# A change to a kernel

A Trainium2 kernel in raw Bass. Each change is traced through the code before it is run; then its result is given, and at the end why.

## The inputs

From the reference program:

~~~python
kernel_name = 'mk_flamingo_gated_d1_seqx_r4_48e99e'
~~~

The reference program's inputs, by name, type and shape:

~~~text
x: float32 [4, 1024, 256]
ctx_1024: float32 [4, 77, 256]
_lenS2: int32 [4]
g_xattn: float32 [1]
g_ffn: float32 [1]
L0_xattn_W: float32 [256, 256]
L0_xattn_b: float32 [256]
L0_ffn_router_w: float32 [8, 256]
L0_ffn_w_gate: float32 [8, 512, 256]
L0_ffn_w_up: float32 [8, 512, 256]
L0_ffn_w_down: float32 [8, 256, 512]
~~~

## The kernel

This version passes the check below. Parts that the changes do not touch are left out, as marked.

~~~python
import concourse.bass as bass
from concourse import mybir
from contextlib import ExitStack
F32 = mybir.dt.float32
F32R = mybir.dt.float32r
BF16 = mybir.dt.bfloat16
I32 = mybir.dt.int32
U32 = mybir.dt.uint32
ALU = mybir.AluOpType
ACT = mybir.ActivationFunctionType
AX = mybir.AxisListType
P = 128
BATCH, SEQ, D = 4, 1024, 256
CTX = 77
NE, HID, TOPK = 8, 512, 2
N = BATCH * SEQ
DC, HC = D // P, HID // P
G = 4
GROUPS = N // (G * P)
HALF = GROUPS // 2
NT = N // P
QT = SEQ // P
KR = 96
OW = D + NE
EPS = 1e-5
MASKED = -float(2 ** 100)
REGION = N + P
TILES = (TOPK * N - NE) // P + NE
SPARE = TILES - TOPK * N // P
ROW = D + 1 + NE
TOK, CW = D, D + 1
XR = 8
TURNS = (TILES - 2) // XR
DOWN = 2 * HID
HALVES, HW = DC, DOWN + HC // DC * D
CUTS = 4
PIECE = HALVES * HW // CUTS
EARLY = 6
def moe_flamingo(nc, x, xT, ctx_rows, ctxT, lens, g_x, g_f, w_rows, wT, b_row, b_col, router, weights, out):
    sorted_rows = nc.dram_tensor("sorted_rows", (NE * REGION + SPARE * P, ROW), F32, kind="Internal").ap()
    es = ExitStack()
    with es:
        def sb(name, shape, dt=F32, stack=es):
            return stack.enter_context(nc.sbuf_tensor(name, shape, dt))
        def pb(name, shape, stack):
            return stack.enter_context(nc.psum_tensor(name, shape, F32))
        def sem(name):
            return es.enter_context(nc.semaphore(name))
# ... lines 49 to 55 left out
        lo = ExitStack()
        raw = [sb(f"raw{h}", [P, NE, HW], F32, lo) for h in range(HALVES)]
        lo.close()
        w_low = [sb(f"w_low{h}", [P, NE * HW], F32R) for h in range(HALVES)]
        w_high0 = sb("w_high0", [P, NE * HW], F32R)
        a = ExitStack()
        xg = sb("xg", [P, 2, G, D], F32, a)
        x2 = sb("x2", [P, 2, G, D], F32, a)
        xTg = sb("xTg", [P, 2, DC, G * P], F32, a)
        pay = sb("pay", [P, 2, G, ROW], F32, a)
        kr = sb("kr", [KR, BATCH, D], F32, a)
        krT = sb("krT", [P, BATCH, DC, KR], F32, a)
        ctxT_sb = sb("ctxT_sb", [P, DC, BATCH * CTX], F32, a)
        w_sb = sb("w_sb", [P, DC, D], F32, a)
# ... lines 70 to 88 left out
        st1 = sb("st1", [P, G, 6], F32, a)
        mv1 = sb("mv1", [P, G, 2], F32, a)
        sm = sb("sm", [P, 2, G, CTX], F32, a)
        mx = sb("mx", [P, G], F32, a)
        ve = sb("ve", [P, 2, 2 * G], F32, a)
# ... lines 94 to 98 left out
        rt = sb("rt", [P, 2, 2 * G], F32, a)
        nb = sb("nb", [P, 2, G], F32, a)
        sr = sb("sr", [P, 2, G, NE], F32, a)
        ex = sb("ex", [P, 2, G, CTX], F32, a)
        rs = sb("rs", [P, 2, G], F32, a)
        eT = sb("eT", [CTX, G * P], F32, a)
        rg = sb("rg", [P, G], F32, a)
        rgt = sb("rgt", [P, G], F32, a)
# ... lines 107 to 109 left out
        st2 = sb("st2", [P, G, 6], F32, a)
# ... lines 111 to 132 left out
        J = sb("J", [1, TILES], F32, a)
# ... lines 134 to 142 left out
        before = sb("before", [1, TILES], F32, a)
        rel = sb("rel", [1, TILES], F32, a)
        rel128 = sb("rel128", [1, TILES], F32, a)
        S = pb("S", [P, 2, 512], a)
        ET = pb("ET", [P, 512], a)
        R = pb("R", [P, 512], a)
        O = pb("O", [P, G, 512], a)
# ... lines 150 to 156 left out
        XT = pb("XT", [P, 2, 512], es)
        GT = pb("GT", [P, 512], es)
        UP = pb("UP", [P, 512], es)
        HT = pb("HT", [P, 512], es)
        Y = pb("Y", [P, 2, 512], es)
# ... lines 162 to 177 left out
        var_ready = sem("var_ready")
        ln_ready = sem("ln_ready")
        rsqrt_ready = sem("rsqrt_ready")
# ... lines 181 to 185 left out
        expT_copied = sem("expT_copied")
        attn_ready = sem("attn_ready")
        attn_used = sem("attn_used")
        bias2_ready = sem("bias2_ready")
        rows_normed = sem("rows_normed")
# ... lines 191 to 214 left out
        passed_sp = sem("passed_sp")
        passed_pool = sem("passed_pool")
        passed_dve = sem("passed_dve")
        x_loaded = [sem(f"x_loaded{i}") for i in range(2)]
        xT_loaded = [sem(f"xT_loaded{i}") for i in range(2)]
        x2_stored = [sem(f"x2_stored{i}") for i in range(2)]
        scattered = [sem(f"scattered{i}") for i in range(2)]
        tile_loaded = [sem(f"tile_loaded{i}") for i in range(XR)]
        SCATTERED0 = 16 * TOPK * G
        X2_STORED0 = 16
        Y_READY0 = 2
        Y_ADDED0 = 16 * 2
        SMALL = 16 * (BATCH + 9)
        STEPS = 26
        def turns(eng, turn):
            with eng.Fori(0, HALF - 1) as i:
                turn(2 * i, 0, i, 2)
                turn(2 * i + 1, 1, i, 2)
            turn(GROUPS - 2, 0, HALF - 1, 1)
            turn(GROUPS - 1, 1, HALF - 1, 0)
        block = es.enter_context(nc.Block())
        @block.sync
        def _(sp):
            x_v = x.rearrange("(n p) d -> p n d", p=P)
            out_v = out[0:N, :].rearrange("(n p) d -> p n d", p=P)
            xT_v = xT.rearrange("(c p) n -> p c n", p=P)
            def load_x(g, r):
                sp.dma_start(xg[:, r], x_v[:, bass.ds(g * G, G), :]).then_inc(x_loaded[r], 16)
            def load_xT(g, r):
                sp.dma_start(xTg[:, r], xT_v[:, :, bass.ds(g * (G * P), G * P)]).then_inc(xT_loaded[r], 16)
            def load_weights(e, done):
                for h in range(HALVES):
                    sp.dma_start(raw[h][:, bass.ds(e, 1), :].rearrange("p e n -> p (e n)"),
                                 weights[bass.ds(e, 1), :, h].rearrange("e p n -> p (e n)")).then_inc(done, 16)
            def small(dst, src):
                sp.dma_start(dst, src).then_inc(small_loaded, 16)
            sp.sem_inc(x2_stored[0], X2_STORED0)
            sp.sem_inc(x2_stored[1], X2_STORED0)
            sp.wait_ge(kr_zeroed, 1)
            small(kr[0:CTX, :, :], ctx_rows.rearrange("b k d -> k b d"))
            for b in range(BATCH):
                small(kr[CTX:CTX + NE, b, :], router)
            small(graw[:, 0:1], g_x.to_broadcast([P, 1]))
            small(graw[:, 1:2], g_f.to_broadcast([P, 1]))
            small(lens_i[:], lens.to_broadcast([P, BATCH]))
            small(w_sb[:], w_rows.rearrange("(c p) d -> p c d", p=P))
            small(bcol[:], b_col)
            small(ctxT_sb[:], ctxT.rearrange("(c p) k -> p c k", p=P))
            small(wT_sb[:, :, 0:D], wT.rearrange("(c p) d -> p c d", p=P))
            small(brow[0:1, 0:D], b_row)
            for g in range(2):
                load_x(g, g)
                load_xT(g, g)
            def turn(k, r, i, behind):
                if behind > 1:
                    sp.wait_ge(scores_ready, k + 1)
                    load_xT(k + 2, r)
                sp.wait_ge(attn_used, k + 1)
                sp.dma_start(out_v[:, bass.ds(k * G, G), :], x2[:, r]).then_inc(x2_stored[r], 16)
                if behind > 1:
                    load_x(k + 2, r)
                    load_weights(k, raw_loaded)
            turns(sp, turn)
            for e in range(EARLY, NE):
                load_weights(e, raw_late)
            sp.wait_ge(tables_ready, 1)
            for e in range(NE):
                at = sp.value_load(pad_row[0:1, e:e + 1], min_val=0, max_val=NE * REGION - P)
                sp.dma_start(sorted_rows[bass.ds(at, P), :], pad_tile[:]).then_inc(pads_written, 16)
            sp.wait_ge(pads_written, 16 * NE)
            for r in range(2):
                sp.wait_ge(scattered[r], SCATTERED0 + 16 * TOPK * G * HALF)
                sp.wait_ge(x2_stored[r], 16 * HALF + X2_STORED0)
            sp.wait_ge(y_added, Y_ADDED0)
            def load_tile(j, s):
                at = sp.value_load(tile_row[0:1, bass.ds(j, 1)], min_val=0,
                                   max_val=NE * REGION + (SPARE - 1) * P)
                sp.dma_start(xt[:, s], sorted_rows[bass.ds(at, P), :]).then_inc(tile_loaded[s], 16)
            for s in range(XR):
                load_tile(s, s)
            with sp.Fori(1, TILES // XR) as i:
                for s in range(XR):
                    sp.wait_ge(y_added, 16 * (XR * i + s - XR + 1) + Y_ADDED0)
                    load_tile(XR * i + s, s)
            for j in range(TILES // XR * XR, TILES):
                sp.wait_ge(y_added, 16 * (j - XR + 1) + Y_ADDED0)
                load_tile(j, j % XR)
            sp.wait_ge(y_added, 16 * TILES + Y_ADDED0)
        @block.gpsimd
        def _(pool):
            nc.gpsimd.memset(ident[:], 1.0)
            nc.gpsimd.memset(tri[:], 1.0)
            nc.gpsimd.memset(ones[:], 1.0)
            nc.gpsimd.memset(pad_tile[:], 0.0)
            nc.gpsimd.memset(one8[:], 1.0).then_inc(pool_consts, 1)
            pool.wait_ge(pool_consts, 1)
            nc.gpsimd.affine_select(out=ident[:], in_=ident[:], pattern=[[-1, P]], compare_op=ALU.is_equal,
                                    fill=0.0, base=0, channel_multiplier=1)
            nc.gpsimd.affine_select(out=tri[:], in_=tri[:], pattern=[[1, P]], compare_op=ALU.is_gt,
                                    fill=0.0, base=0, channel_multiplier=-1)
            for ramp, step, count, by_partition in ((kpos, 1, CTX, 0), (qpos, P, QT, 1), (iota_e, 1, NE, 0),
                                                    (region, REGION, NE, 0), (J, 1, TILES, 0), (tok, P, NT, 1),
                                                    (need, CUTS, NE, 0)):
                nc.gpsimd.iota(ramp[:], [[step, count]], base=2 if ramp is need else 0,
                               channel_multiplier=by_partition,
                               allow_small_or_imprecise_dtypes=True).then_inc(pool_consts, 1)
            nc.gpsimd.iota(pad_tile[:, TOK:TOK + 1].bitcast(I32), [[1, 1]], base=N,
                           channel_multiplier=1).then_inc(pads_ready, 1)
            pool.wait_ge(pads_ready, 1)
            spare = sorted_rows[NE * REGION:, :].rearrange("(k p) c -> p k c", p=P)
            for r, tiles in enumerate(((0, SPARE // 2), (SPARE // 2, SPARE))):
                count = tiles[1] - tiles[0]
                nc.gpsimd.dma_start(spare[:, tiles[0]:tiles[1], :],
                                    pad_tile[:].unsqueeze(1).to_broadcast([P, count, ROW])
                                    ).then_inc(scattered[r], SCATTERED0)
            nc.gpsimd.dma_start(out[N:N + P, :], pad_tile[:, 0:D]).then_inc(y_added, Y_ADDED0)
            def turn(k, r, i, behind):
                pool.wait_ge(rows_normed, k + 1)
                pool.wait_ge(slots_ready, k + 1)
                pool.sem_inc(passed_pool)
                for t in range(G):
                    for e in range(TOPK):
                        nc.gpsimd.indirect_dma_start(
                            out=sorted_rows,
                            out_offset=bass.IndirectOffsetOnAxis(ap=slot[:, r, e, t:t + 1], axis=0),
                            in_=pay[:, r, t, :], in_offset=None).then_inc(scattered[r], 16)
            turns(pool, turn)
            def add(j, s):
                pool.wait_ge(y_ready, j + 1 + Y_READY0)
                pool.wait_ge(y_added, 16 * j + Y_ADDED0)
                pool.sem_inc(passed_pool)
                nc.gpsimd.indirect_dma_start(
                    out=out, out_offset=bass.IndirectOffsetOnAxis(ap=xt[:, s, TOK:TOK + 1].bitcast(I32), axis=0),
                    in_=y[:, s % 2, :], in_offset=None, compute_op=ALU.add).then_inc(y_added, 16)
            with pool.Fori(0, TILES // XR) as i:
                for s in range(XR):
                    add(XR * i + s, s)
            for j in range(TILES // XR * XR, TILES):
                add(j, j % XR)
        @block.scalar
        def _(act):
            act.sem_inc(y_ready, Y_READY0)
            act.wait_ge(small_loaded, SMALL)
            nc.scalar.activation(gates[:], graw[:], ACT.Tanh).then_inc(gates_ready, 1)
            nc.scalar.preload_act_table_set("natural_log_exp_and_others")
            for b in range(BATCH):
                act.wait_ge(krT_ready, b + 1)
                nc.scalar.copy(krT[:, b], O[:, b, 0:DC * KR].rearrange("p (c k) -> p c k", c=DC)).then_inc(krT_copied, 1)
            act.wait_ge(wr_ready, 1)
            nc.scalar.copy(brow[0:1, D:OW], R[0:1, 0:NE])
            nc.scalar.copy(wT_sb[:, :, D:OW], ET[:, 0:DC * NE].rearrange("p (c k) -> p c k", c=DC)).then_inc(wr_copied, 1)
            for b in range(BATCH):
                act.wait_ge(vw_ready, b + 1)
                nc.scalar.copy(vw[:, b], O[0:CTX, b, 0:OW]).then_inc(vw_copied, 1)
            def inverse_sqrt(k, r):
                act.wait_ge(var_ready, k + 2)
                nc.scalar.activation(lnv[:], ve[:, r], ACT.Ln).then_inc(ln_ready, 1)
                act.wait_ge(ln_ready, k + 2)
                nc.scalar.activation(rt0[:], lnv[:], ACT.Exp, scale=-0.5).then_inc(rsqrt_ready, 1)
            def exponentials(g, q):
                act.wait_ge(negmax_ready, g + 1)
                for t in range(G):
                    last = nc.scalar.activation(ex[:, q, t], sm[:, q, t], ACT.Exp, bias=nb[:, q, t:t + 1],
                                                scale=rt[:, 1 - q, t:t + 1], accum_out=rs[:, q, t:t + 1])
                last.then_inc(exp_ready, 1)
            def copy_expT(g):
                act.wait_ge(expT_ready, g + 1)
                nc.scalar.copy(eT[:], ET[0:CTX, :]).then_inc(expT_copied, 1)
            inverse_sqrt(-1, 1)
            exponentials(0, 0)
            copy_expT(0)
            def turn(k, r, i, behind):
                def norm(t):
                    return nc.scalar.activation(pay[:, r, t, 0:D], x2[:, r, t], ACT.Identity,
                                                bias=nmr2[:, r, t:t + 1], scale=rstd2[:, r, t:t + 1])
                inverse_sqrt(k, r)
                if behind > 0:
                    exponentials(k + 1, 1 - r)
                act.wait_ge(gap_ready, k + 1)
                nc.scalar.activation(ed[:], dl[:], ACT.Exp).then_inc(gap_exp_ready, 1)
                act.wait_ge(bias2_ready, k + 1)
                act.wait_ge(scattered[r], 16 * TOPK * G * i + SCATTERED0)
                norm(0)
                norm(1)
                if behind > 0:
                    copy_expT(k + 1)
                norm(2)
                norm(3)
                nc.scalar.copy(pay[:, r, :, TOK].bitcast(I32), tok[:, bass.ds(k * G, G)]).then_inc(rows_normed, 1)
            turns(act, turn)
            def cut_high(e, h, at, size):
                return nc.scalar.copy(w_high[h][:, bass.ds(e * HW + at, size)],
                                      raw[h][:, bass.ds(e, 1), at:at + size].rearrange("p e n -> p (e n)"))
            def cut_all_high(e):
                for h in range(HALVES):
                    last = cut_high(e, h, 0, HW)
                last.then_inc(weight_high, 1)
            act.wait_ge(raw_loaded, 16 * HALVES * EARLY)
            cut_all_high(0)
            def tile_highs(j, s):
                act.wait_ge(tileT_ready, j + 1)
                nc.scalar.copy(xtT[:, s % 2, 0], XT[:, s % 2, 0:D]).then_inc(tile_high, 1)
            def silu(j, s):
                act.wait_ge(gate_ready, j + 1)
                nc.scalar.activation(hid[:], GT[:], ACT.Silu).then_inc(silu_ready, 1)
            def hidden_highs(j):
                act.wait_ge(hiddenT_ready, j + 1)
                nc.scalar.copy(hT[:, 0], HT[:]).then_inc(hidden_high, 1)
            def weigh(j, s, e):
                act.wait_ge(down_ready, j + 1)
                act.wait_ge(y_added, 16 * (j - 1) + Y_ADDED0)
                nc.scalar.mul(y[:, s % 2], Y[:, s % 2, 0:D], xt[:, s, bass.ds(e + CW, 1)]).then_inc(y_ready, 1)
            act.wait_ge(tables_ready, 1)
            is_skewed = act.value_load(skewed[:], min_val=0, max_val=1)
            with act.If(is_skewed == 1):
                act.wait_ge(raw_late, 16 * HALVES * (NE - EARLY))
                for e in range(1, NE):
                    cut_all_high(e)
# ... lines 433 to 435 left out
            def turn(j, s, after=2, piece_of=None):
                hidden_highs(j)
                e = act.value_load(tile_expert[0:1, bass.ds(j, 1)], min_val=0, max_val=NE - 1)
                if after > 0:
                    silu(j + 1, s + 1)
                if after > 1:
                    tile_highs(j + 2, s + 2)
                if piece_of is not None:
                    with act.If(is_skewed == 0):
                        at = s % CUTS * PIECE
                        cut_high(piece_of, at // HW, at % HW, PIECE).then_inc(weight_high, 1)
                weigh(j, s, e)
            act.wait_ge(raw_late, 16 * HALVES * (NE - EARLY))
            with act.Fori(0, NE // 2 - 1) as i:
                for s in range(XR):
# ... lines 451 to 459 left out
        def _(dve):
            tt, ts, stt = nc.vector.tensor_tensor, nc.vector.tensor_scalar, nc.vector.scalar_tensor_tensor
            def per_expert(v):
                return v.unsqueeze(2).to_broadcast([P, G, NE])
            def per_tile(v):
                return v.unsqueeze(1).to_broadcast([P, G, NE])
            nc.vector.memset(kr[:], 0.0).then_inc(kr_zeroed, 1)
            nc.vector.memset(carry[:], 0.0)
            nc.vector.memset(ve[:], 1.0)
            nc.vector.memset(ones_row[:], 1.0).then_inc(setup_steps, 1)
            dve.wait_ge(setup_steps, 1)
            dve.wait_ge(small_loaded, SMALL)
# ... lines 472 to 479 left out
            for b in range(BATCH):
                ts(kr[:, b], kr[:, b], kmv[:, b, 0:1], None, ALU.subtract).then_inc(keys_centred, 1)
            nc.vector.tensor_copy(lens_f[:], lens_i[:]).then_inc(setup_steps, 1)
            dve.wait_ge(setup_steps, 4)
            dve.wait_ge(pool_consts, 8)
# ... lines 485 to 489 left out
            dve.wait_ge(gates_ready, 1)
            base = [0, 0]
            def mark(ins):
                base[1] += 1
                ins.then_inc(dve_steps, 1)
                return base[1]
            def after(step):
                dve.wait_ge(dve_steps, base[0] + step)
            def statistics(st, source):
                for t in range(G):
                    last = nc.vector.bn_stats(st[:, t], source[:, t])
                return last
            def aggregates(mv, st):
                dve.sem_inc(passed_dve)
                for t in range(G):
                    last = nc.vector.bn_aggr(mv[:, t], st[:, t])
                return last
            def variances(out_, mv):
                return ts(out_, mv[:, :, 1], EPS, float(D), ALU.add, ALU.mult)
            def masked_scores(g, q, b):
                dve.wait_ge(scores_ready, g + 1)
                for t in range(G):
                    last = stt(out=sm[:, q, t], in0=kmask[:, bass.ds(b * CTX, CTX)],
                               scalar=qmask[:, bass.ds(g * G + t, 1)],
                               in1=S[:, q, t * KR:t * KR + CTX], op0=ALU.mult, op1=ALU.add)
                return last
            def router_part(q):
                nc.vector.tensor_copy(
                    sr[:, q], S[:, q, 0:G * KR].rearrange("p (t k) -> p t k", t=G)[:, :, CTX:CTX + NE]
                ).then_inc(scores_free, 1)
            def refine(k, r):
                dve.wait_ge(rsqrt_ready, k + 2)
                after(mark(tt(out=rt0sq[:], in0=rt0[:], in1=rt0[:], op=ALU.mult)))
                after(mark(tt(out=rt0v[:], in0=rt0sq[:], in1=ve[:, r], op=ALU.mult)))
                after(mark(ts(rt0c[:], rt0v[:], -0.5, 1.5, ALU.mult, ALU.add)))
                return mark(tt(out=rt[:, r], in0=rt0c[:], in1=rt0[:], op=ALU.mult))
            def negated_maxima(q):
                stt(out=nb[:, q], in0=mx[:], scalar=-1.0, in1=rt[:, 1 - q, 0:G],
                    op0=ALU.mult, op1=ALU.mult).then_inc(negmax_ready, 1)
            dve.wait_ge(x_loaded[0], 16)
            after(mark(statistics(st1, xg[:, 0])))
            after(mark(aggregates(mv1, st1)))
            variances(ve[:, 1, 0:G], mv1).then_inc(var_ready, 1)
            scores0 = mark(masked_scores(0, 0, 0))
            router_part(0)
            after(scores0)
            nc.vector.tensor_reduce(mx[:], sm[:, 0], axis=AX.X, op=ALU.max)
            after(refine(-1, 1))
            negated_maxima(0)
            base[0] = base[1]
            first = base[0]
            def turn(k, r, i, behind):
                base[0], base[1] = k * STEPS + first, 0
                q, b1 = 1 - r, i + r
                dve.wait_ge(exp_ready, k + 1)
                inv = mark(nc.vector.reciprocal(rg[:], rs[:, r]))
                if behind > 0:
                    dve.wait_ge(x_loaded[q], 16 * (i + r) + 16)
                    stats1 = mark(statistics(st1, xg[:, q]))
                after(inv)
                factor = mark(ts(rgt[:], rg[:], gates[:, 0:1], None, ALU.mult))
                if behind > 0:
                    after(stats1)
                    moments1 = mark(aggregates(mv1, st1))
                after(factor)
                dve.wait_ge(x2_stored[r], 16 * i + X2_STORED0)
                dve.wait_ge(attn_ready, k + 1)
                tt(out=lg0[:], in0=O[:, :, D:OW], in1=per_expert(rgt[:]), op=ALU.mult)
                for t in range(G):
                    last = stt(out=x2[:, r, t], in0=O[:, t, 0:D], scalar=rgt[:, t:t + 1], in1=xg[:, r, t],
                               op0=ALU.mult, op1=ALU.add)
                last.then_inc(attn_used, 1)
                if behind > 0:
                    after(moments1)
                    variances(ve[:, r, 0:G], mv1)
                dve.wait_ge(attn_used, k + 1)
                stats2 = mark(statistics(st2, x2[:, r]))
                sums = mark(tt(out=lg1[:], in0=lg0[:], in1=sr[:, r], op=ALU.add))
                after(stats2)
                moments2 = mark(aggregates(mv2, st2))
                after(moments2)
                variances(ve[:, r, G:2 * G], mv2).then_inc(var_ready, 1)
                if behind > 0:
                    scores = mark(masked_scores(k + 1, q, b1))
                    router_part(q)
                    after(scores)
                    nc.vector.tensor_reduce(mx[:], sm[:, q], axis=AX.X, op=ALU.max)
                after(refine(k, r))
                if behind > 0:
                    negated_maxima(q)
                root = mark(ts(rstd2[:, r], rt[:, r, G:2 * G], float(D) ** 0.5, None, ALU.mult))
                after(root)
                logits = mark(tt(out=lg[:], in0=lg1[:], in1=per_expert(rstd2[:, r]), op=ALU.mult))
                stt(out=nmr2[:, r], in0=mv2[:, :, 0], scalar=-1.0, in1=rstd2[:, r],
                    op0=ALU.mult, op1=ALU.mult).then_inc(bias2_ready, 1)
                after(logits)
                dve.sem_inc(passed_dve)
                for t in range(G):
                    last = nc.vector.max(m8[:, t], lg[:, t])
                largest = mark(last)
                after(largest)
                tt(out=dl[:], in0=m8[:, :, 1], in1=m8[:, :, 0], op=ALU.subtract).then_inc(gap_ready, 1)
                for t in range(G):
                    last = nc.vector.max_index(mi[:, t], m8[:, t], lg[:, t])
                after(mark(last))
                for e in range(TOPK):
                    last = tt(out=oh[:, e], in0=per_tile(iota_e[:]), in1=per_expert(mi[:, :, e]), op=ALU.is_equal)
# ... lines 597 to 613 left out
                with nc.allow_low_precision(reason="whole numbers below 2**24, summed in float32"):
                    nc.vector.tensor_reduce(slot[:, r], po[:], axis=AX.X, op=ALU.add)
                after(first_w)
                second_w = mark(tt(out=wk[:, 1], in0=wk[:, 0], in1=ed[:], op=ALU.mult))
                dve.wait_ge(picks_ready, k + 1)
                counted = mark(nc.vector.tensor_reduce(npicks[:], picks[:].rearrange("p t e -> p e t"),
                                                       axis=AX.X, op=ALU.add))
                after(second_w)
                for e in range(TOPK):
                    last = tt(out=cw[:, e], in0=oh[:, e], in1=per_expert(wk[:, e]), op=ALU.mult)
                weighed = mark(last)
                after(counted)
                carried = mark(tt(out=carry[:], in0=carry[:], in1=npicks[:], op=ALU.add))
                after(weighed)
                tt(out=pay[:, r, :, CW:ROW], in0=cw[:, 0], in1=cw[:, 1], op=ALU.add).then_inc(slots_ready, 1)
                if behind > 0:
                    assert base[1] == STEPS, base[1]
            turns(dve, turn)
            done = [0]
            def step(ins):
                done[0] += 1
                ins.then_inc(table_steps, 1)
                dve.wait_ge(table_steps, done[0])
            dve.wait_ge(counts_ready, 1)
            nc.vector.tensor_copy(cnt[:], R[0:1, 0:NE])
            step(ts(nti[:], R[0:1, 0:NE], float(P - 1), None, ALU.add))
            tt(out=pad_row[:], in0=region[0:1, :], in1=cnt[:], op=ALU.add)
            step(nc.vector.tensor_single_scalar(nts[:], nti[:], P.bit_length() - 1, ALU.logical_shift_right))
            step(nc.vector.tensor_copy(ntf[:], nts[:]))
            step(nc.vector.tensor_tensor_scan(cum[:], one8[:], ntf[:], 0.0, ALU.mult, ALU.add))
            tt(out=start[:], in0=cum[:], in1=ntf[:], op=ALU.subtract)
            step(tt(out=past[:], in0=J[:].unsqueeze(2).to_broadcast([1, TILES, NE]),
# ... lines 646 to 657 left out
            def cut_low(e, h, at, size):
                return tt(out=w_low[h][:, bass.ds(e * HW + at, size)],
                          in0=raw[h][:, bass.ds(e, 1), at:at + size].rearrange("p e n -> p (e n)"),
                          in1=w_high[h][:, bass.ds(e * HW + at, size)].bitcast(F32), op=ALU.subtract)
            def cut_all_low(e):
                dve.wait_ge(weight_high, e + 1)
                for h in range(HALVES):
                    last = cut_low(e, h, 0, HW)
                last.then_inc(weight_low, 1)
            cut_all_low(0)
            def tile_lows(j, s):
                dve.wait_ge(tile_high, j + 1)
                tt(out=xtT[:, s % 2, 1], in0=XT[:, s % 2, 0:D], in1=xtT[:, s % 2, 0].bitcast(F32),
                   op=ALU.subtract).then_inc(tile_low, 1)
            def gate_up(j, s):
                dve.wait_ge(up_ready, j + 1)
                tt(out=hid[:], in0=hid[:], in1=UP[:], op=ALU.mult).then_inc(hidden_ready, 1)
            def hidden_lows(j):
                dve.wait_ge(hidden_high, j + 1)
                tt(out=hT[:, 1], in0=HT[:], in1=hT[:, 0].bitcast(F32), op=ALU.subtract).then_inc(hidden_low, 1)
# ... lines 678 to 685 left out
            def turn(j, s, after=2, piece_of=None):
                hidden_lows(j)
                if after > 1:
                    tile_lows(j + 2, s + 2)
                if after == 1:
                    dve.wait_ge(silu_ready, j + 2)
                if after > 0:
                    gate_up(j + 1, s + 1)
                if piece_of is not None:
                    with dve.If(is_skewed == 0):
                        dve.wait_ge(weight_high, j + 2)
                        at = s % CUTS * PIECE
                        last = cut_low(piece_of, at // HW, at % HW, PIECE)
                        if s % CUTS == CUTS - 1:
                            last.then_inc(weight_low, 1)
# ... lines 701 to 711 left out
        def _(pe):
            mm = nc.tensor.matmul
            pe.wait_ge(pool_consts, 2)
            for b in range(BATCH):
                pe.wait_ge(keys_centred, b + 1)
                for c in range(DC):
                    last = nc.tensor.transpose(O[:, b, c * KR:(c + 1) * KR], kr[:, b, c * P:(c + 1) * P],
                                               ident[0:KR, 0:KR])
                last.then_inc(krT_ready, 1)
            pe.wait_ge(krT_copied, BATCH)
            def scores(g, r, b):
                for t in range(G):
                    for c in range(DC):
                        last = mm(S[:, r, t * KR:(t + 1) * KR], xTg[:, r, c, t * P:(t + 1) * P],
                                  krT[:, bass.ds(b, 1), c, :].rearrange("p b k -> p (b k)"),
                                  start=(c == 0), stop=(c == DC - 1))
                last.then_inc(scores_ready, 1)
            pe.wait_ge(small_loaded, SMALL)
            routerT = krT[:, 0, :, CTX:CTX + NE]
            for dc in range(DC):
# ... lines 732 to 737 left out
            for g in range(2):
                pe.wait_ge(xT_loaded[g], 16)
                scores(g, g, 0)
            pe.wait_ge(wr_copied, 1)
            for b in range(BATCH):
                for c in range(DC):
                    mm(O[0:CTX, b, 0:OW], ctxT_sb[:, c, b * CTX:(b + 1) * CTX], wT_sb[:, c], start=(c == 0), stop=False)
                mm(O[0:CTX, b, 0:OW], ones_row[:], brow[:], start=False, stop=True).then_inc(vw_ready, 1)
            pe.wait_ge(vw_copied, BATCH)
            def transpose_exp(g, r):
                pe.wait_ge(exp_ready, g + 1)
                for t in range(G):
                    last = nc.tensor.transpose(ET[0:CTX, t * P:(t + 1) * P], ex[:, r, t], ident[:])
                last.then_inc(expT_ready, 1)
            def attention(g, b):
                pe.wait_ge(expT_copied, g + 1)
                for t in range(G):
                    last = mm(O[:, t, 0:OW], eT[:, t * P:(t + 1) * P],
                              vw[:, bass.ds(b, 1), :].rearrange("p b k -> p (b k)"), start=True, stop=True)
                last.then_inc(attn_ready, 1)
            transpose_exp(0, 0)
            attention(0, 0)
            def turn(k, r, i, behind):
                if behind > 0:
                    pe.wait_ge(expT_copied, k + 1)
                    transpose_exp(k + 1, 1 - r)
                if behind > 1:
                    pe.wait_ge(xT_loaded[r], 16 * i + 32)
                    pe.wait_ge(scores_free, k + 1)
                    scores(k + 2, r, i + 1)
                pe.wait_ge(picks_ready, k + 1)
                ranks = R[:, 0:G * NE].rearrange("p (t e) -> p t e", t=G)
                mm(ranks, ones[:], carry[:].unsqueeze(1).to_broadcast([P, G, NE]), start=True, stop=False)
                for t in range(G - 1):
                    mm(ranks[:, t + 1:G], ones[:], picks[:, t:t + 1].to_broadcast([P, G - 1 - t, NE]),
                       start=False, stop=False, skip_group_check=True)
                mm(ranks, tri[:], picks[:], start=False, stop=True).then_inc(ranks_ready, 1)
                if behind > 0:
                    pe.wait_ge(attn_used, k + 1)
                    attention(k + 1, i + r)
            turns(pe, turn)
            pe.wait_ge(slots_ready, GROUPS)
            mm(R[:, 0:NE], ones[:], carry[:], start=True, stop=True).then_inc(counts_ready, 1)
            def expert(j):
                return pe.value_load(tile_expert[0:1, bass.ds(j, 1)], min_val=0, max_val=NE - 1)
            def transpose_tile(s):
                for c in range(DC):
                    last = nc.tensor.transpose(XT[:, s % 2, c * P:(c + 1) * P], xt[:, s % XR, c * P:(c + 1) * P], ident[:])
                last.then_inc(tileT_ready, 1)
            parts = (w_high, w_low)
            HI_LO = ((0, 0), (0, 1), (1, 0))
            def first_layer(bank, s, e, k):
                for c in range(DC):
                    for n, (px, pw) in enumerate(HI_LO):
                        last = mm(bank[:], xtT[:, s % 2, px, c * P:(c + 1) * P],
                                  parts[pw][c][:, bass.ds(e * HW + k * HID, HID)],
                                  start=(c == 0 and n == 0), stop=(c == DC - 1 and n == 2))
                return last
            def gate(j, s, e):
                pe.wait_ge(tile_low, j + 1)
                first_layer(GT, s, e, 0).then_inc(gate_ready, 1)
            def up(j, s, e):
                first_layer(UP, s, e, 1).then_inc(up_ready, 1)
            def transpose_hidden(j, s):
                pe.wait_ge(hidden_ready, j + 1)
                for c in range(HC):
                    last = nc.tensor.transpose(HT[:, c * P:(c + 1) * P], hid[:, c * P:(c + 1) * P], ident[:])
                last.then_inc(hiddenT_ready, 1)
            def down(j, s, e):
                pe.wait_ge(hidden_low, j + 1)
                for px in range(2):
                    for c in range(HC):
                        for pw in range(2 - px):
                            last = mm(Y[:, s % 2, 0:D], hT[:, px, c * P:(c + 1) * P],
                                      parts[pw][c // (HC // DC)][:, bass.ds(e * HW + DOWN + c % (HC // DC) * D, D)],
                                      start=(px == 0 and c == 0 and pw == 0), stop=(px == 1 and c == HC - 1))
                last.then_inc(down_ready, 1)
            def turn(j, s, turns, e=None, e1=None, after=2):
                e2 = None
                transpose_hidden(j, s)
                if after > 0:
                    if e1 is None:
                        e1 = expert(j + 1)
                    gate(j + 1, s + 1, e1)
                if after > 1:
                    pe.wait_ge(tile_loaded[(s + 2) % XR], 16 * (turns + 1 + (s + 2) // XR))
                    transpose_tile(s + 2)
                if after > 0:
                    up(j + 1, s + 1, e1)
                if after > 1:
                    e2 = expert(j + 2)
                if e is None:
                    e = expert(j)
                down(j, s, e)
                return e1, e2
            pe.wait_ge(tables_ready, 1)
            e = expert(0)
            for j in range(2):
                pe.wait_ge(tile_loaded[j], 16)
                transpose_tile(j)
            gate(0, 0, e)
# ... lines 839 to 846 left out
def kernel(x, ctx_1024, _lenS2, g_xattn, g_ffn, L0_xattn_W, L0_xattn_b, L0_ffn_router_w, L0_ffn_w_gate,
# ... lines 848 to 851 left out
    rows = np.asarray(x).reshape(N, D)
    ctx = np.asarray(ctx_1024)
    W = np.asarray(L0_xattn_W)
    b = np.asarray(L0_xattn_b)
    def by_chunk(w):
        e, rows_, cols = w.shape
        return w.reshape(e, rows_ // P, P, cols).transpose(0, 2, 1, 3)
# ... lines 859 to 871 left out
    for name, a in laid_out.items():
        a = np.ascontiguousarray(a)
        arrays[f"in_{name}"] = a
        args.append(nc.dram_tensor(f"in_{name}", a.shape, mybir.dt.from_np(a.dtype), kind="ExternalInput").ap())
    args.append(nc.dram_tensor("out_rows", (N + P, D), F32, kind="ExternalOutput").ap())
# ... lines 877 to 880 left out
~~~

## The check

Each version is built for the chip and then run in the instruction-level simulator with its race detector on. The run must end, and the outputs must be finite and agree with the reference within bounds. A version can fail by a data race, a semaphore race, a deadlock, NaN or inf, wrong values, a read of memory that it has not written, or a refusal by the build. The simulator fills memory that was never written with NaN and refuses most reads of bytes that still belong to an earlier tile.

## Change 1, to the kernel above

~~~diff
--- before.py
+++ after.py
@@ -59,8 +59,7 @@
         w_low = [sb(f"w_low{h}", [P, NE * HW], F32R) for h in range(HALVES)]
         w_high0 = sb("w_high0", [P, NE * HW], F32R)
         a = ExitStack()
-        xg = sb("xg", [P, 2, G, D], F32, a)
-        x2 = sb("x2", [P, 2, G, D], F32, a)
+        xg = sb("xg", [P, 4 * G, D], F32, a)
         xTg = sb("xTg", [P, 2, DC, G * P], F32, a)
         pay = sb("pay", [P, 2, G, ROW], F32, a)
         kr = sb("kr", [KR, BATCH, D], F32, a)
@@ -222,6 +221,7 @@
         tile_loaded = [sem(f"tile_loaded{i}") for i in range(XR)]
         SCATTERED0 = 16 * TOPK * G
         X2_STORED0 = 16
+        NORMED0 = 2
         Y_READY0 = 2
         Y_ADDED0 = 16 * 2
         SMALL = 16 * (BATCH + 9)
@@ -232,14 +232,16 @@
                 turn(2 * i + 1, 1, i, 2)
             turn(GROUPS - 2, 0, HALF - 1, 1)
             turn(GROUPS - 1, 1, HALF - 1, 0)
+        def slot_of(r, i):
+            return (i % 2) * (2 * G) + r * G
         block = es.enter_context(nc.Block())
         @block.sync
         def _(sp):
             x_v = x.rearrange("(n p) d -> p n d", p=P)
             out_v = out[0:N, :].rearrange("(n p) d -> p n d", p=P)
             xT_v = xT.rearrange("(c p) n -> p c n", p=P)
-            def load_x(g, r):
-                sp.dma_start(xg[:, r], x_v[:, bass.ds(g * G, G), :]).then_inc(x_loaded[r], 16)
+            def load_x(g, r, i):
+                sp.dma_start(xg[:, bass.ds(slot_of(r, i), G)], x_v[:, bass.ds(g * G, G), :]).then_inc(x_loaded[r], 16)
             def load_xT(g, r):
                 sp.dma_start(xTg[:, r], xT_v[:, :, bass.ds(g * (G * P), G * P)]).then_inc(xT_loaded[r], 16)
             def load_weights(e, done):
@@ -250,6 +252,7 @@
                 sp.dma_start(dst, src).then_inc(small_loaded, 16)
             sp.sem_inc(x2_stored[0], X2_STORED0)
             sp.sem_inc(x2_stored[1], X2_STORED0)
+            sp.sem_inc(rows_normed, NORMED0)
             sp.wait_ge(kr_zeroed, 1)
             small(kr[0:CTX, :, :], ctx_rows.rearrange("b k d -> k b d"))
             for b in range(BATCH):
@@ -263,16 +266,21 @@
             small(wT_sb[:, :, 0:D], wT.rearrange("(c p) d -> p c d", p=P))
             small(brow[0:1, 0:D], b_row)
             for g in range(2):
-                load_x(g, g)
+                load_x(g, g, 0)
                 load_xT(g, g)
             def turn(k, r, i, behind):
                 if behind > 1:
+                    sp.wait_ge(var_ready, k + 1)
+                    sp.wait_ge(x2_stored[r], 16 * i + X2_STORED0)
+                    sp.wait_ge(rows_normed, k - 1 + NORMED0)
+                    load_x(k + 2, r, i + 1)
                     sp.wait_ge(scores_ready, k + 1)
+                    sp.sem_inc(passed_sp)
                     load_xT(k + 2, r)
                 sp.wait_ge(attn_used, k + 1)
-                sp.dma_start(out_v[:, bass.ds(k * G, G), :], x2[:, r]).then_inc(x2_stored[r], 16)
-                if behind > 1:
-                    load_x(k + 2, r)
+                sp.sem_inc(passed_sp)
+                sp.dma_start(out_v[:, bass.ds(k * G, G), :], xg[:, bass.ds(slot_of(r, i), G)]).then_inc(x2_stored[r], 16)
+                if behind > 1:
                     load_weights(k, raw_loaded)
             turns(sp, turn)
             for e in range(EARLY, NE):
@@ -329,7 +337,7 @@
                                     ).then_inc(scattered[r], SCATTERED0)
             nc.gpsimd.dma_start(out[N:N + P, :], pad_tile[:, 0:D]).then_inc(y_added, Y_ADDED0)
             def turn(k, r, i, behind):
-                pool.wait_ge(rows_normed, k + 1)
+                pool.wait_ge(rows_normed, k + 1 + NORMED0)
                 pool.wait_ge(slots_ready, k + 1)
                 pool.sem_inc(passed_pool)
                 for t in range(G):
@@ -367,37 +375,39 @@
                 act.wait_ge(vw_ready, b + 1)
                 nc.scalar.copy(vw[:, b], O[0:CTX, b, 0:OW]).then_inc(vw_copied, 1)
             def inverse_sqrt(k, r):
-                act.wait_ge(var_ready, k + 2)
+                act.wait_ge(var_ready, k + 3)
                 nc.scalar.activation(lnv[:], ve[:, r], ACT.Ln).then_inc(ln_ready, 1)
-                act.wait_ge(ln_ready, k + 2)
+                act.wait_ge(ln_ready, k + 3)
                 nc.scalar.activation(rt0[:], lnv[:], ACT.Exp, scale=-0.5).then_inc(rsqrt_ready, 1)
-            def exponentials(g, q):
+            def exponentials(g, r):
                 act.wait_ge(negmax_ready, g + 1)
                 for t in range(G):
-                    last = nc.scalar.activation(ex[:, q, t], sm[:, q, t], ACT.Exp, bias=nb[:, q, t:t + 1],
-                                                scale=rt[:, 1 - q, t:t + 1], accum_out=rs[:, q, t:t + 1])
+                    last = nc.scalar.activation(ex[:, r, t], sm[:, r, t], ACT.Exp, bias=nb[:, r, t:t + 1],
+                                                scale=rt[:, r, t:t + 1], accum_out=rs[:, r, t:t + 1])
                 last.then_inc(exp_ready, 1)
             def copy_expT(g):
                 act.wait_ge(expT_ready, g + 1)
                 nc.scalar.copy(eT[:], ET[0:CTX, :]).then_inc(expT_copied, 1)
-            inverse_sqrt(-1, 1)
-            exponentials(0, 0)
-            copy_expT(0)
+            for g in range(2):
+                inverse_sqrt(g - 2, g)
+                exponentials(g, g)
+                copy_expT(g)
             def turn(k, r, i, behind):
                 def norm(t):
-                    return nc.scalar.activation(pay[:, r, t, 0:D], x2[:, r, t], ACT.Identity,
+                    rows = xg[:, bass.ds(slot_of(r, i) + t, 1), :].rearrange("p t d -> p (t d)")
+                    return nc.scalar.activation(pay[:, r, t, 0:D], rows, ACT.Identity,
                                                 bias=nmr2[:, r, t:t + 1], scale=rstd2[:, r, t:t + 1])
                 inverse_sqrt(k, r)
-                if behind > 0:
-                    exponentials(k + 1, 1 - r)
+                if behind > 1:
+                    exponentials(k + 2, r)
                 act.wait_ge(gap_ready, k + 1)
                 nc.scalar.activation(ed[:], dl[:], ACT.Exp).then_inc(gap_exp_ready, 1)
                 act.wait_ge(bias2_ready, k + 1)
                 act.wait_ge(scattered[r], 16 * TOPK * G * i + SCATTERED0)
                 norm(0)
                 norm(1)
-                if behind > 0:
-                    copy_expT(k + 1)
+                if behind > 1:
+                    copy_expT(k + 2)
                 norm(2)
                 norm(3)
                 nc.scalar.copy(pay[:, r, :, TOK].bitcast(I32), tok[:, bass.ds(k * G, G)]).then_inc(rows_normed, 1)
@@ -495,9 +505,11 @@
                 return base[1]
             def after(step):
                 dve.wait_ge(dve_steps, base[0] + step)
-            def statistics(st, source):
-                for t in range(G):
-                    last = nc.vector.bn_stats(st[:, t], source[:, t])
+            def rows(r, i, t):
+                return xg[:, bass.ds(slot_of(r, i) + t, 1), :].rearrange("p t d -> p (t d)")
+            def statistics(st, r, i):
+                for t in range(G):
+                    last = nc.vector.bn_stats(st[:, t], rows(r, i, t))
                 return last
             def aggregates(mv, st):
                 dve.sem_inc(passed_dve)
@@ -518,65 +530,66 @@
                     sr[:, q], S[:, q, 0:G * KR].rearrange("p (t k) -> p t k", t=G)[:, :, CTX:CTX + NE]
                 ).then_inc(scores_free, 1)
             def refine(k, r):
-                dve.wait_ge(rsqrt_ready, k + 2)
+                dve.wait_ge(rsqrt_ready, k + 3)
                 after(mark(tt(out=rt0sq[:], in0=rt0[:], in1=rt0[:], op=ALU.mult)))
                 after(mark(tt(out=rt0v[:], in0=rt0sq[:], in1=ve[:, r], op=ALU.mult)))
                 after(mark(ts(rt0c[:], rt0v[:], -0.5, 1.5, ALU.mult, ALU.add)))
                 return mark(tt(out=rt[:, r], in0=rt0c[:], in1=rt0[:], op=ALU.mult))
             def negated_maxima(q):
-                stt(out=nb[:, q], in0=mx[:], scalar=-1.0, in1=rt[:, 1 - q, 0:G],
+                stt(out=nb[:, q], in0=mx[:], scalar=-1.0, in1=rt[:, q, 0:G],
                     op0=ALU.mult, op1=ALU.mult).then_inc(negmax_ready, 1)
-            dve.wait_ge(x_loaded[0], 16)
-            after(mark(statistics(st1, xg[:, 0])))
-            after(mark(aggregates(mv1, st1)))
-            variances(ve[:, 1, 0:G], mv1).then_inc(var_ready, 1)
-            scores0 = mark(masked_scores(0, 0, 0))
-            router_part(0)
-            after(scores0)
-            nc.vector.tensor_reduce(mx[:], sm[:, 0], axis=AX.X, op=ALU.max)
-            after(refine(-1, 1))
-            negated_maxima(0)
-            base[0] = base[1]
-            first = base[0]
+            for g in range(2):
+                dve.wait_ge(x_loaded[g], 16)
+                after(mark(statistics(st1, g, 0)))
+                after(mark(aggregates(mv1, st1)))
+                variances(ve[:, g, 0:G], mv1).then_inc(var_ready, 1)
+                scores0 = mark(masked_scores(g, g, 0))
+                router_part(g)
+                after(scores0)
+                nc.vector.tensor_reduce(mx[:], sm[:, g], axis=AX.X, op=ALU.max)
+                after(refine(g - 2, g))
+                negated_maxima(g)
+            first = base[1]
             def turn(k, r, i, behind):
-                base[0], base[1] = k * STEPS + first, 0
-                q, b1 = 1 - r, i + r
+                base[0] = base[0] + base[1] if behind == 0 else k * STEPS + first
+                base[1] = 0
                 dve.wait_ge(exp_ready, k + 1)
                 inv = mark(nc.vector.reciprocal(rg[:], rs[:, r]))
-                if behind > 0:
-                    dve.wait_ge(x_loaded[q], 16 * (i + r) + 16)
-                    stats1 = mark(statistics(st1, xg[:, q]))
+                if behind > 1:
+                    dve.wait_ge(x_loaded[r], 16 * (i + 1) + 16)
+                    dve.sem_inc(passed_dve)
+                    stats1 = mark(statistics(st1, r, i + 1))
                 after(inv)
                 factor = mark(ts(rgt[:], rg[:], gates[:, 0:1], None, ALU.mult))
-                if behind > 0:
+                if behind > 1:
                     after(stats1)
                     moments1 = mark(aggregates(mv1, st1))
                 after(factor)
-                dve.wait_ge(x2_stored[r], 16 * i + X2_STORED0)
                 dve.wait_ge(attn_ready, k + 1)
                 tt(out=lg0[:], in0=O[:, :, D:OW], in1=per_expert(rgt[:]), op=ALU.mult)
                 for t in range(G):
-                    last = stt(out=x2[:, r, t], in0=O[:, t, 0:D], scalar=rgt[:, t:t + 1], in1=xg[:, r, t],
+                    last = stt(out=rows(r, i, t), in0=O[:, t, 0:D], scalar=rgt[:, t:t + 1], in1=rows(r, i, t),
                                op0=ALU.mult, op1=ALU.add)
                 last.then_inc(attn_used, 1)
-                if behind > 0:
+                if behind > 1:
                     after(moments1)
                     variances(ve[:, r, 0:G], mv1)
                 dve.wait_ge(attn_used, k + 1)
-                stats2 = mark(statistics(st2, x2[:, r]))
+                dve.sem_inc(passed_dve)
+                stats2 = mark(statistics(st2, r, i))
                 sums = mark(tt(out=lg1[:], in0=lg0[:], in1=sr[:, r], op=ALU.add))
                 after(stats2)
                 moments2 = mark(aggregates(mv2, st2))
                 after(moments2)
                 variances(ve[:, r, G:2 * G], mv2).then_inc(var_ready, 1)
-                if behind > 0:
-                    scores = mark(masked_scores(k + 1, q, b1))
-                    router_part(q)
+                if behind > 1:
+                    scores = mark(masked_scores(k + 2, r, i + 1))
+                    router_part(r)
                     after(scores)
-                    nc.vector.tensor_reduce(mx[:], sm[:, q], axis=AX.X, op=ALU.max)
+                    nc.vector.tensor_reduce(mx[:], sm[:, r], axis=AX.X, op=ALU.max)
                 after(refine(k, r))
-                if behind > 0:
-                    negated_maxima(q)
+                if behind > 1:
+                    negated_maxima(r)
                 root = mark(ts(rstd2[:, r], rt[:, r, G:2 * G], float(D) ** 0.5, None, ALU.mult))
                 after(root)
                 logits = mark(tt(out=lg[:], in0=lg1[:], in1=per_expert(rstd2[:, r]), op=ALU.mult))
@@ -626,8 +639,7 @@
                 carried = mark(tt(out=carry[:], in0=carry[:], in1=npicks[:], op=ALU.add))
                 after(weighed)
                 tt(out=pay[:, r, :, CW:ROW], in0=cw[:, 0], in1=cw[:, 1], op=ALU.add).then_inc(slots_ready, 1)
-                if behind > 0:
-                    assert base[1] == STEPS, base[1]
+                assert behind < 2 or base[1] == STEPS, base[1]
             turns(dve, turn)
             done = [0]
             def step(ins):
@@ -757,14 +769,15 @@
                 last.then_inc(attn_ready, 1)
             transpose_exp(0, 0)
             attention(0, 0)
+            transpose_exp(1, 1)
             def turn(k, r, i, behind):
-                if behind > 0:
-                    pe.wait_ge(expT_copied, k + 1)
-                    transpose_exp(k + 1, 1 - r)
                 if behind > 1:
                     pe.wait_ge(xT_loaded[r], 16 * i + 32)
                     pe.wait_ge(scores_free, k + 1)
                     scores(k + 2, r, i + 1)
+                if behind > 0:
+                    pe.wait_ge(attn_used, k + 1)
+                    attention(k + 1, i + r)
                 pe.wait_ge(picks_ready, k + 1)
                 ranks = R[:, 0:G * NE].rearrange("p (t e) -> p t e", t=G)
                 mm(ranks, ones[:], carry[:].unsqueeze(1).to_broadcast([P, G, NE]), start=True, stop=False)
@@ -772,9 +785,8 @@
                     mm(ranks[:, t + 1:G], ones[:], picks[:, t:t + 1].to_broadcast([P, G - 1 - t, NE]),
                        start=False, stop=False, skip_group_check=True)
                 mm(ranks, tri[:], picks[:], start=False, stop=True).then_inc(ranks_ready, 1)
-                if behind > 0:
-                    pe.wait_ge(attn_used, k + 1)
-                    attention(k + 1, i + r)
+                if behind > 1:
+                    transpose_exp(k + 2, r)
             turns(pe, turn)
             pe.wait_ge(slots_ready, GROUPS)
             mm(R[:, 0:NE], ones[:], carry[:], start=True, stop=True).then_inc(counts_ready, 1)
~~~

### Trace

1. Hunks in order.
- `xg` becomes `[P, 4 * G, D]`; `x2` disappears.
- `NORMED0 = 2` and `slot_of(r, i)` are new.
- SP: `load_x` takes `i`, moves to the front of the turn, and waits on `var_ready`, `x2_stored`, `rows_normed`; the store reads `xg`; `rows_normed` gets +2.
- Pool: the `rows_normed` wait shifts by 2.
- ACT: the `var_ready`/`ln_ready` offset is 3; two groups go in the prologue; exponentials and `copy_expT` run for `k + 2`; `rt` index becomes `r`.
- DVE: `rows`, `statistics`, the offset in `refine`, a two-group prologue, new `base` arithmetic, in-place residual, and `x2_stored` wait removed.
- PE: `transpose_exp(1, 1)` in the prologue; attention moves before the ranks; `transpose_exp(k + 2)` goes last.

2. Sizes. GROUPS = 8, HALF = 4. Loop turns are k = 0..5 with behind = 2, then k = 6 (behind 1) and k = 7 (behind 0). Old `xg` plus `x2` is 8192 + 8192 bytes; new `xg` is 16*256*4 = 16384. Later addresses in that stack do not move. Slots start at 0, 4 for even i and 8, 12 for odd i; the largest end is 16, in bounds.

3. Can a load overwrite rows in use? In turn k, `load_x(k + 2, r, i + 1)` goes where group k-2 was. Its last readers are the store, ACT's norm and DVE's second statistics.
- `x2_stored[r]` >= 16*i + 16 counts i stores, up to group k-2.
- `rows_normed` >= k + 1 is the two seeds plus k-1 norms, up to group k-2.
- `var_ready` >= k + 1: two prologue increments plus turns 0..k-2, where the last reads `st2` after `stats2`.
For k = 0 the values 1, 16 and 1 are met by seeds and prologue. For k = 4 they are 5, 48 and 5, so group 2 is finished. For k = 5 the same holds for group 3.

4. Is `x_loaded` ambiguous with two loads per parity? DVE turn k waits for 16*(i + 1) + 16. The next load of that parity is issued in SP turn k+2 after `var_ready` >= k + 3, which DVE turn k signals after its own `x_loaded` wait. One load is in flight per semaphore. The in-place `stt` of turn k reads data waited for in turn k-2, or in the prologue.

5. Seeds. SP raises `rows_normed` by 2 before it issues any x load, and ACT's first increment depends on that load through `bias2_ready`. Pool needs k + 3, both seeds plus k + 1 norms. No other mixture reaches it. SP's own waits at k = 0 and 1 follow its increment.

6. `exp_ready` is now earlier: group k's is signalled in ACT turn k-2, before norm(k-2). Could DVE turn k overwrite `rstd2[:, r]` or `nmr2[:, r]` while norm(k-2) reads? Before that, `refine(k, r)` waits for `rsqrt_ready` >= k + 3, raised by ACT in turn k. ACT's queue is strict FIFO with that activation after the norms, so this is ordered.
`dl` is written after the same wait.

7. `rt`, `nb`, `sm`, `rs`, `ex` by parity. `exponentials(k + 2, r)` waits for `negmax_ready` >= k + 3, two from the prologue plus turn k. By then DVE has taken the reciprocal of old `rs[:, r]` and has waited `attn_ready` >= k + 1, which lies behind PE's transpose of old `ex[:, r]`. In the other direction DVE rewrites `sm`, `rt`, `nb` only after `exp_ready` >= k + 1. `rt[:, r, 0:G]` comes from `ve[:, r, 0:G]`, variances of group k+2, the right group.
`sr[:, r]`: `sums` reads it before `after(moments2)`, whose count includes `sums`; `router_part(r)` writes later.

8. `ET`, `eT` and `O`. In turn k PE runs attention(k+1) after `expT_copied` >= k + 2, then `transpose_exp(k + 2)`. The copy has finished with `ET`, so the bank has no conflict. ACT rewrites `eT` only on `expT_ready` >= k + 3, after the attention matmuls, since the Trainium skill's TensorE page has matmuls complete in program order. `O` is rewritten after `attn_used` >= k + 1. In turn 6 attention(7) needs `expT_copied` 8, made in ACT turn 5. The prologue has the same order for groups 0 and 1.

9. `S`: `scores(k + 2, r, i + 1)` waits `scores_free` >= k + 1, group k's read. `masked_scores` waits `scores_ready` k + 3. Batch of group k+2 is i + 1 and of k+1 is i + r, both right.

10. Deadlock? At k = 2: SP waits for norm(0); that needs bias2 from DVE turn 0 and `copy_expT(2)`, which needs the last PE lines of turn 0. Those need `picks_ready` 1 from DVE turn 0, which needs x and xT of group 2, loaded by SP turn 0. No edge goes back to SP turn 2. DVE turn 1 needs attention(1) from PE turn 0 and group 3 from SP turn 1, with norms up to -1 only. PE turn k's attention needs ACT turn k-1, whose scatter wait is for group k-3. The graph closes downward.

11. Step counts. The prologue marks 7 per group, so `first` = 14 with `base[0]` 0. Full turns keep the same marks, 26. Turn 6 starts at 156 + 14 = 170 and omits three marks, giving 23; turn 7 starts at 193 through `base[0] + base[1]`. Lines 597 to 613 are left out; their count is covered by the assertion for full turns.

12. The removed DVE wait on `x2_stored`. It also ordered stores before later code. ACT's `cut_all_high(0)` writes `w_high[1]`, whose allocation is left out (within lines 150 to 156). If it lies over `xg` from byte 0, its 6144 bytes cover slots 0 to 5, rows of groups 4 and 5, which SP stores still read. ACT waits `raw_loaded` >= 192, all twelve loads; expert 4's and 5's loads follow those stores on the same SP queue, with 128 outer partitions on both, so 16 engines. The Trainium skill's DMA page says a later descriptor's completion in one queue of one engine guarantees that an earlier one finished reading. That covers a store's read of SBUF, though not its write to DRAM. The final SP waits for 80 cover the DRAM side before tile loads. On the chip this closes; a stricter detector is a residual risk.

13. Stores 6 and 7 go without a per-turn wait, so two may share a semaphore. The only later wait is for the full 16*4 + 16 = 80, which partial counts cannot meet.

14. Operands. `rows(r, i, t)` is `[P, D]` in SBUF; the in-place `stt` reads and writes identical elements. `i % 2` on a loop value is new; no printed line shows it refused.

15. Weighing: counters, parities and tail turns agree. The riskiest new access is the store's read from `xg`, against the next load (closed by `sp.wait_ge(x2_stored[r], 16 * i + X2_STORED0)`) and against the phase-two reuse of step 12 (closed by queue read order). The forecast is a pass, with a data race as the main alternative.

Verdict before the run: it passes the check (chance of passing: 66 in 100).

### Result

The version passed the check.

## Why change 1 passed

A near version failed with a semaphore race:

~~~text
SemaphoreRace: DVE (I-2461) waits for semaphore $156 x_loaded0 >= 16, which can be met by SP (I-69) (incremented it to 16) and also by SP (I-108) (incremented it to 32): on hardware the wait may pass after either.
~~~

From that version to this one:

~~~diff
--- before.py
+++ after.py
@@ -271,4 +271,5 @@
             def turn(k, r, i, behind):
                 if behind > 1:
+                    sp.wait_ge(var_ready, k + 1)
                     sp.wait_ge(x2_stored[r], 16 * i + X2_STORED0)
                     sp.wait_ge(rows_normed, k - 1 + NORMED0)
~~~

The easiest place to break was the first reload of each parity. In the passing kernel `load_x(k + 2, r)` came after `sp.wait_ge(attn_used, k + 1)`, so DVE was past its prologue wait. Change 1 moves the load ahead of that wait.

At k = 0 the other two new waits ask for `x2_stored[0]` >= 16 and `rows_normed` >= 1. SP's own `sem_inc` seeds meet both, so they order nothing. At k = 1 the seeds also suffice (16 and 2).

`sp.wait_ge(var_ready, k + 1)` needs 1 at k = 0. DVE raises it only after `dve.wait_ge(x_loaded[g], 16)` for group 0. At k = 1 it needs 2, after the same wait for group 1. From k = 2 on, `rows_normed` already implies the DVE wait of turn k-2.

The near version lacks exactly this line. Its message has DVE waiting for `x_loaded0` >= 16, met by I-69 (16) or I-108 (32): likely group 0's load and group 2's.

The deciding rule comes from the message: a wait must not be one that an increment it did not count can meet, unless that increment is ordered after the wait or after the increments that the wait counted. The Trainium skill's DMA page gives the chip side: two DMAs in flight on one semaphore can fill the count with part of each, so the wait may pass before group 0 has landed. The near version on a chip is not run.

The trace in hindsight. Step 4 decided it: the next load waits for `var_ready` >= k + 3, signalled after DVE's own `x_loaded` wait. Its count is right, but it follows DVE turns and leaves the prologue wait, the one in the near message, unworked. Step 3 noted that at k = 0 the waits are met by "seeds and prologue" without saying that the prologue's `var_ready` is what orders the load. Step 15 ranked the `x2_stored` wait as the closing line; at k = 0 and 1 that wait is met by its seed.



Step 12 rested on a guess about the left-out allocation of `w_high[1]`. The pass settles, for the simulator, its detector doubt and step 14's doubt about `i % 2`, and shows that no step-count fault from the left-out DVE lines was met. It settles nothing about the chip.

To carry over. When a DMA load is moved ahead of the wait that held it and gets seeded waits in its place, work the first turns by hand and check that some unseeded wait still puts the load after the consumer's earlier wait on the same semaphore, or after the increments that this wait counted, prologue waits included.
